# A change to a kernel

A Trainium2 kernel in raw Bass. Each change is traced through the code before it is run; then its result is given, and at the end why.

## The inputs

The reference program's inputs, by name, type and shape:

~~~text
x: float32 [8, 128, 256]
ctx_2048: float32 [8, 128, 256]
L0_attn_wq: float32 [256, 2048]
L0_attn_wk: float32 [256, 2048]
L0_attn_wv: float32 [256, 2048]
L0_attn_conv_q: float32 [4, 2048]
L0_attn_conv_k: float32 [4, 2048]
L0_attn_conv_v: float32 [4, 2048]
L0_attn_wfa: float32 [256, 128]
L0_attn_wfb: float32 [128, 16]
L0_attn_wb: float32 [256, 16]
L0_attn_wga: float32 [256, 128]
L0_attn_wgb: float32 [128, 2048]
L0_attn_a_log: float32 [16]
L0_attn_dt_bias: float32 [16]
L0_attn_o_norm_w: float32 [128]
L0_attn_wo: float32 [2048, 256]
L0_attn_ln1_w: float32 [256]
L0_attn_ln2_w: float32 [256]
L0_attn_w_gate: float32 [256, 1024]
L0_attn_w_up: float32 [256, 1024]
L0_attn_w_down: float32 [1024, 256]
L0_xattn_gamma: float32 []
L0_ffn_w_router: float32 [64, 256]
L0_ffn_w_gate: float32 [64, 256, 192]
L0_ffn_w_up: float32 [64, 256, 192]
L0_ffn_w_down: float32 [64, 192, 256]
L0_ffn_w_sh_gate: float32 [256, 192]
L0_ffn_w_sh_up: float32 [256, 192]
L0_ffn_w_sh_down: float32 [192, 256]
~~~

## The kernel

This version passes the check below. Parts that the changes do not touch are left out, as marked.

~~~python
from contextlib import ExitStack
import concourse.bass as bass
from concourse import mybir
ACT = mybir.ActivationFunctionType
ALU = mybir.AluOpType
F32 = mybir.dt.float32
BF16 = mybir.dt.bfloat16
F16 = mybir.dt.float16
U32 = mybir.dt.uint32
AX_X = mybir.AxisListType.X
P = 128
B = 8
D = 256
KD = D // P
TOK = B * P
H = 16
HALF = TOK // 2
I1 = 1024
NI = I1 // P
XH = 8
XD = P // XH
# ... lines 22 to 27 stand in the diff
GRP = P // C
NG = E // GRP
RING = 7
XG = 4
QB = 32
NQ = P // QB
LOGQ = 5
# ... lines 35 to 41 stand in the diff
HT_CONV, HT_G, HT_SB, HT = 0, 12, 12 + B, 12 + 2 * B
def constant_table(np):
    r = np.arange(P)[:, None]
    c = np.arange(P)[None, :]
    j = np.arange(QB)[None, :]
    t = np.zeros((P, NCONST), np.float32)
    def put(name, v):
        a, b = CONST[name]
        t[:, a:b] = v
    put("ident", r == c)
    put("incl", r <= c)
    put("strict", r > c)
    put("before", r < c)
    put("ylevel", np.concatenate([(((r % QB) >> (k + 1)) == (j >> (k + 1))) & ((r >> k) % 2 == 1) & ((j >> k) % 2 == 0)
                                  for k in range(1, LOGQ)], axis=1))
    put("identc", (r % QB) == j)
# ... lines 58 to 64 stand in the diff
    if not isinstance(count, int) or count > 0:
        eng.wait_ge(sem, count)
def clear_semaphores(nc, sems):
# ... lines 68 to 78 left out
class Room:
    def __init__(self, arena, start):
        self.arena, self.at = arena, start
    def take(self, *shape):
        n = 1
        for s in shape:
            n *= s
        v = self.arena[:, self.at:self.at + n]
        self.at += n
        assert self.at <= self.arena.shape[1], self.at
        if len(shape) == 2:
            v = v.rearrange("p (a b) -> p a b", b=shape[1])
        elif len(shape) == 3:
            v = v.rearrange("p (a b c) -> p a b c", b=shape[1], c=shape[2])
        elif len(shape) == 4:
            v = v.rearrange("p (a b c d) -> p a b c d", b=shape[1], c=shape[2], d=shape[3])
        return v
def halves(v):
    return v.rearrange("p b t -> p (b t)")
def build_prepare(nc, a, fixed, room, ps):
# ... lines 99 to 112 left out
    sm = room.take(6, B)
    spt, sp1, spr = room.take(2, B, H), room.take(2, B, H), room.take(2, B, H)
    cexp = room.take(4)
    consts, x0, hT, lowg, heads = fixed["consts"], fixed["x0"], fixed["hT"], fixed["lowg"], fixed["heads"]
    def const(name):
        return consts[:, CONST[name][0]:CONST[name][1]]
    hps = ps[:, 0:2 * TOK].rearrange("p (k n) -> p k n", k=KD)
    tps = ps[:, 4 * HALF:4 * HALF + 3 * 64].rearrange("p (j r) -> p j r", j=3)
# ... lines 121 to 124 left out
    with ExitStack() as ctx:
        def sem(name):
            made.append(ctx.enter_context(nc.semaphore(name)))
            return made[-1]
# ... lines 129 to 221 left out
        def _(pe):
            pe.wait_ge(c_in, 16)
            pe.wait_ge(w_in, W_ALL)
            ident = const("ident")
# ... lines 226 to 247 left out
def build_delta(nc, a, fixed, room, ps, wo, wo_in):
    consts, hT, lowg, heads, o_all = fixed["consts"], fixed["hT"], fixed["lowg"], fixed["heads"], fixed["o_all"]
# ... lines 250 to 253 left out
    def const(name):
        return consts[:, CONST[name][0]:CONST[name][1]]
# ... lines 256 to 261 left out
    ident, incl = const("ident"), const("incl")
# ... lines 263 to 274 left out
    rest = room.take(B, P)
# ... lines 276 to 296 left out
    def bank(v, n):
        return v[:, n * HB:(n + 1) * HB, :]
# ... lines 299 to 301 left out
    with ExitStack() as ctx:
        def sem(name):
            made.append(ctx.enter_context(nc.semaphore(name)))
            return made[-1]
# ... lines 306 to 344 left out
            def body(h, par, front, middle, solve, tail):
                f, s = h + 1, h - 1
                if front and more(f + 1):
                    sp.wait_ge(kproj_done, f + 1)
                    sp.nop(nofuse=True)
                    load(wk, "wk", f + 1, wk_in)
                    sp.wait_ge(qproj_done, f + 1)
                    sp.nop(nofuse=True)
                    load(wq, "wq", f + 1, wq_in)
                if middle and more(h + 1):
                    sp.wait_ge(vproj_done, h + 1)
                    sp.nop(nofuse=True)
                    load(wv, "wv", h + 1, wv_in)
                if solve and more(s + 1):
                    sp.wait_ge(gproj_done, s + 1)
                    sp.nop(nofuse=True)
                    load_gate(s + 1)
# ... lines 362 to 368 left out
        def _(pe):
# ... lines 370 to 383 left out
            def tiles(dst, lhs, rhs):
                for b in range(B):
                    for q in range(NQ):
                        s = slice(q * QB, (q + 1) * QB)
                        last = nc.tensor.matmul(dst[s, b, :], lhs[s, b, :], rhs[s, b, :], start=True, stop=True,
                                                tile_position=(q * QB, q * QB))
                return last
            def pairs(dst, dq, lhs, rhs, lq):
                for b in range(B):
                    for q in (0, 2):
                        i, o = slice((lq + q) * QB, (lq + q + 1) * QB), slice((dq + q) * QB, (dq + q + 1) * QB)
                        last = nc.tensor.matmul(dst[o, b, :], lhs[i, b, :], rhs[i, b, :], start=True, stop=True,
                                                tile_position=((lq + q) * QB, (dq + q) * QB))
                return last
            def body(h, par, front, middle, solve, tail):
# ... lines 399 to 488 left out
                def some(n):
# ... lines 490 to 896 left out
                    nc.gpsimd.tensor_tensor(gm, dec, over_b(const("before"), P), ALU.mult).then_inc(strict_made, 1)
# ... lines 898 to 911 left out
def build_mlp(nc, a, fixed, room, ps, wo, wo_in):
    consts, x0, o_all, x1 = fixed["consts"], fixed["x0"], fixed["o_all"], fixed["x1"]
    ident = consts[:, CONST["ident"][0]:CONST["ident"][1]]
# ... lines 915 to 923 left out
    sg = [room.take(TOK) for _ in range(2)]
    ln2 = room.take(KD)
    ms, rms = room.take(B), room.take(B)
    tmp = room.take(B)
    with ExitStack() as ctx:
        def sem(name):
            return ctx.enter_context(nc.semaphore(name))
# ... lines 931 to 933 left out
        gate_done, up_done, sg_made, m_made = sem("gate_done"), sem("up_done"), sem("sg_made"), sem("m_made")
# ... lines 935 to 987 left out
        def _(dve):
            for b in range(B):
                if b % 2 == 0:
                    dve.wait_ge(oproj_done, b // 2 + 1)
                nc.vector.tensor_tensor(xa[:, b, :], x0[:, b, :], tok_cols(b), ALU.add).then_inc(xa_made, 1)
# ... lines 993 to 995 left out
            for c in range(NI):
                dve.wait_ge(sg_made, c + 1)
                dve.wait_ge(up_done, c + 1)
                nc.vector.tensor_tensor(mT[:, c, :], sg[c % 2], up_ps(c), ALU.mult).then_inc(m_made, 1)
# ... lines 1000 to 1005 left out
        def _(act):
# ... lines 1007 to 1013 left out
            for k in range(KD):
                nc.scalar.activation(h2T[:, k, :], hps[:, k, :], ACT.Copy, scale=ln2[:, k:k + 1]).then_inc(h2T_made, 1)
            for c in range(NI):
                act.wait_ge(gate_done, c + 1)
                if c >= 2:
                    act.wait_ge(m_made, c - 1)
                nc.scalar.activation(sg[c % 2], gate_ps(c), ACT.Silu).then_inc(sg_made, 1)
        @block.gpsimd
        def _(pool):
            pool.wait_ge(ms_made, B)
            nc.gpsimd.tensor_scalar(tmp, ms, 1.0 / D, 1e-6, ALU.mult, ALU.add).then_inc(pool_step, 1)
            pool.wait_ge(pool_step, 1)
            nc.gpsimd.tensor_tensor(rms, tmp, fixed["mhalf"].broadcast_to([P, B]), ALU.pow).then_inc(rms_made, 1)
            pool.wait_ge(x_in, 48)
            nc.gpsimd.tensor_tensor(xr, xr, xa, ALU.add).then_inc(xr_made, 1)
def layernorm_stats(nc, dve, pool_like, x, stats, mv, done, step):
    for b in range(B):
        nc.vector.bn_stats(stats[:, b, :], x[:, b, :]).then_inc(step, 1)
    for b in range(B):
        dve.wait_ge(step, b + 1)
        nc.vector.bn_aggr(mv[:, b, :], stats[:, b, :]).then_inc(done, 1)
def gate_up_loads(sp, a, ring, g, slot, arrived):
    wgu = ring["wgu"][slot]
    for j, name in enumerate(("e_gate", "e_up")):
        sp.dma_start(wgu[:, j].rearrange("p e k n -> p e (k n)"),
                     a[name].rearrange("(g e) (p k) n -> g p e (k n)", e=GRP, k=KD)[g]).then_inc(arrived, 16)
def down_load(sp, a, ring, g, slot, arrived):
    wd = ring["wd"][slot]
# ... lines 1042 to 1048 stand in the diff
    NJ = XH // 2
    yq = room.take(B, D)
    stats, mv = room.take(B, 6), room.take(B, 2)
# ... lines 1052 to 1054 left out
    cb = fixed["ctx"]
    cm = [room.take(XH, D) for _ in range(2)]
    cT = [room.take(2, XH, XD + 1) for _ in range(2)]
# ... lines 1058 to 1064 stand in the diff
        return ps[:, i * HALF:(i + 1) * HALF]
    res_ps = bank(4)[:, 0:2 * XH * (XD + 1)].rearrange("p (q h c) -> p q h c", q=2, h=XH)
    cT_ps = bank(5)[:, 0:2 * P].rearrange("p (l h c) -> p l h c", l=2, h=XH)
    rT_ps = bank(6)[:, 0:D]
    NU = NJ * 2
    with ExitStack() as ctx:
        def sem(name):
            return ctx.enter_context(nc.semaphore(name))
        stat_step, stat_made, r_step, r_made, yq_made = sem("xstat_step"), sem("xstat_made"), sem("xr_step"), sem("xr_made"), sem("yq_made")
        gam_in, cb_in, yb_made, cm_made = sem("gam_in"), [sem("ctx_first_in"), sem("ctx_rest_in")], sem("yb_made"), sem("cm_made")
# ... lines 1075 to 1081 stand in the diff
        def sequences(eng, body):
            body(0, 0, False)
            body(1, 1, False)
# ... lines 1085 to 1090 left out
        def _(sp):
            sp.dma_start(gam, a["gamma"].partition_broadcast(P)).then_inc(gam_in, 16)
            rows = a["ctx"].rearrange("b p l -> p b l")
            sp.dma_start(cb[:, 0:2, :], rows[:, 0:2, :]).then_inc(cb_in[0], 16)
            sp.dma_start(cb[:, 2:B, :], rows[:, 2:B, :]).then_inc(cb_in[1], 16)
# ... lines 1096 to 1109 stand in the diff
            nc.gpsimd.tensor_scalar(r1, mv[:, :, 1], 1e-5, None, ALU.add).then_inc(r_step, 1)
            pool.wait_ge(r_step, 1)
            nc.gpsimd.tensor_tensor(r2, r1, mhalf.broadcast_to([P, B]), ALU.pow).then_inc(r_step, 1)
            pool.wait_ge(r_step, 2)
            nc.gpsimd.tensor_scalar(r3, r2, XD ** -0.5, None, ALU.mult).then_inc(r_made, 1)
            def body(b, par):
                if not (isinstance(b, int) and b < 2):
                    pool.wait_ge(s_done, NU * b - NU)
                pool.wait_ge(yq_made, B)
                pool.nop(nofuse=True)
                nc.gpsimd.tensor_copy(yb[par], yq[:, b, :]).then_inc(yb_made, 1)
                pool.wait_ge(ctx_in(b), 16)
                pool.nop(nofuse=True)
                for n in range(2):
                    hs = slice(n * XH // 2, (n + 1) * XH // 2)
                    nc.gpsimd.tensor_tensor(cm[par][:, hs, :], cb[:, b, :].unsqueeze(1).broadcast_to([P, XH // 2, D]),
                                            headmask[:, hs].unsqueeze(2).broadcast_to([P, XH // 2, D]), ALU.mult).then_inc(cm_made, 1)
# ... lines 1127 to 1173 left out
            def body(b, par, last_one):
                for un in range(NU):
                    transposes(b, un)
                    if un + 2 < NU:
                        scores(b, par, un + 2)
                    elif not last_one:
                        if un + 2 == NU:
                            start(b + 1, 1 - par)
                        scores(b + 1, 1 - par, un + 2 - NU)
                    if un:
                        values(b, par, un - 1)
                    elif not (isinstance(b, int) and b == 0):
                        values(b - 1, 1 - par, NU - 1)
                    if un == 1 and not (isinstance(b, int) and b == 0):
                        result_T(b - 1)
                    if un == NU // 2 and not last_one:
                        ctx_T(b + 1, 1 - par)
# ... lines 1191 to 1199 left out
        def _(dve):
# ... lines 1201 to 1222 left out
            def divide(b):
                dve.wait_ge(res_done, NU * b + NU)
                need(dve, rT_done, b)
                nc.vector.reciprocal(rec, res_ps[:, :, :, XD:XD + 1]).then_inc(rec_made, 1)
                dve.wait_ge(rec_made, b + 1)
                nc.vector.tensor_tensor(ret, res_ps[:, :, :, 0:XD], rec.broadcast_to([P, 2, XH, XD]), ALU.mult).then_inc(ret_made, 1)
            def add(b):
                dve.wait_ge(rT_done, b + 1)
                nc.vector.scalar_tensor_tensor(x1[:, b, :], rT_ps, gam, x1[:, b, :], ALU.mult, ALU.add).then_inc(x2_made, 1)
            def body(b, par, last_one):
                started = not (isinstance(b, int) and b == 0)
                for un in range(NU):
                    copy_T(b, un)
                    if un + 2 < NU:
                        maxima(b, un + 2)
                    elif not last_one:
                        maxima(b + 1, un + 2 - NU)
                    if un == 0 and started:
                        divide(b - 1)
                    if un == 2 and started:
                        add(b - 1)
                    if un == NU // 2 and not last_one:
                        copy_ctx(b + 1, 1 - par)
# ... lines 1246 to 1253 left out
            def body(b, par):
                for un in range(NU):
                    act.wait_ge(max_made, NU * b + un + 1)
                    need(act, pT_done, NU * b + un - 1)
                    for o in range(2):
                        last = nc.scalar.activation(pr[un % 2][:, o, :], bank(un % 2)[:, o * D:(o + 1) * D], ACT.Exp,
                                                    bias=nmax[:, un % 2, o:o + 1])
                    last.then_inc(exp_made, 1)
# ... lines 1262 to 1265 left out
                body(i * 2 + 1, 1)
def build_route(nc, a, fixed, room, ps, scratch):
    consts, x2, mhalf = fixed["consts"], fixed["x1"], fixed["mhalf"]
# ... lines 1269 to 1320 stand in the diff
            for k in range(KD):
                last = nc.tensor.transpose(wps[:, k, :], wr[0:E, k * P:(k + 1) * P], ident[0:E, 0:E])
            last.then_inc(wrT_done, 1)
            for b in range(B):
                pe.wait_ge(xf_made, b + 1)
                for k in range(KD):
                    last = nc.tensor.transpose(hps[:, k, b * P:(b + 1) * P], xf[:, b, k * P:(k + 1) * P], ident)
            last.then_inc(xfT_done, 1)
            pe.wait_ge(wrT_made, 1)
            pe.wait_ge(xfT_made, KD)
            for b in range(B):
                for k in range(KD):
# ... lines 1333 to 1347 stand in the diff
                for b2 in range(b + 1):
# ... lines 1349 to 1357 stand in the diff
                                            wsd[0:IH, c, :], start=(c == 0), stop=(c == 1))
            last.then_inc(sh_done, 1)
        @block.scalar
        def _(act):
            nc.scalar.activation(onesb, const("ones"), ACT.Copy).then_inc(cvt, 1)
            nc.scalar.activation(beforeb, const("before"), ACT.Copy).then_inc(cvt, 1)
            act.wait_ge(wrT_done, 1)
            nc.scalar.activation(wrT, wps, ACT.Copy).then_inc(wrT_made, 1)
            act.wait_ge(xfT_done, 1)
            for k in range(KD):
# ... lines 1368 to 1373 stand in the diff
                    act.wait_ge(sh_m_made, 1)
                nc.scalar.activation(ssg[0:IH], ps[0:IH, 0:TOK], ACT.Silu).then_inc(sh_sg_made, 1)
        @block.vector
        def _(dve):
            n = [0]
            def then(ins):
                n[0] += 1
                ins.then_inc(step, 1)
                dve.wait_ge(step, n[0])
            layernorm_stats(nc, dve, None, x2, stats, mv, stat_made, stat_step)
            dve.wait_ge(r_step, 2)
            for b in range(B):
                nc.vector.tensor_scalar(xf[:, b, :], x2[:, b, :], mv[:, b, 0:1], r2[:, b:b + 1],
                                        ALU.subtract, ALU.mult).then_inc(xf_made, 1)
            dve.wait_ge(lg_done, 1)
            then(nc.vector.tensor_copy(lg, lps))
            for b in range(B):
# ... lines 1391 to 1571 stand in the diff
    "x": "x", "ctx": "ctx_2048", "wq": "L0_attn_wq", "wk": "L0_attn_wk", "wv": "L0_attn_wv", "conv_q": "L0_attn_conv_q",
    "conv_k": "L0_attn_conv_k", "conv_v": "L0_attn_conv_v", "wfa": "L0_attn_wfa", "wfb": "L0_attn_wfb", "wb": "L0_attn_wb",
# ... lines 1574 to 1579 left out
ARENA = 53200
def decoder_kernel(nc, a, out, scratch):
    with ExitStack() as ctx:
        arena = ctx.enter_context(nc.sbuf_tensor("arena", [P, ARENA], F32))
        psum = ctx.enter_context(nc.psum_tensor("psum", [P, 8 * HALF], F32))
        wo_in = ctx.enter_context(nc.semaphore("wo_in"))
        ring_in = [ctx.enter_context(nc.semaphore(f"ring_in{i}")) for i in range(RING)]
        ps = psum[:, :]
        base = Room(arena, 0)
        fixed = {"consts": base.take(NCONST), "mhalf": base.take(1), "onw": base.take(1), "x0": base.take(B, D)}
# ... lines 1590 to 1595 left out
        clear_semaphores(nc, build_prepare(nc, a, fixed, prep, ps))
        fixed["o_all"] = base.take(H, TOK)
        split = (KD + 1) * TOK // D
        wo = [Room(arena, low).take(split, D), Room(arena, ARENA - (H - split) * D).take(H - split, D)]
        clear_semaphores(nc, build_delta(nc, a, fixed, base, ps, wo, wo_in))
        assert base.at <= ARENA - (H - split) * D
        fixed["x1"] = Room(arena, low).take(B, D)
        build_mlp(nc, a, fixed, Room(arena, after_prepare + H * TOK), ps, wo, wo_in)
        rest = Room(arena, low + B * D)
        ring = {"wgu": [], "wd": []}
# ... lines 1606 to 1617 stand in the diff
    import numpy as np
    import concourse.bacc as bacc
    from concourse.bass_utils import run_bass_kernel_spmd
    nc = bacc.Bacc("TRN2", target_bir_lowering=False, num_devices=1)
    arrays, a = {}, {}
    for name, full in NAMES.items():
        v = np.ascontiguousarray(inputs[full])
        if v.ndim == 0:
# ... lines 1626 to 1636 stand in the diff
~~~

## The check

Each version is built for the chip and then run in the instruction-level simulator with its race detector on. The run must end, and the outputs must be finite and agree with the reference within bounds. A version can fail by a data race, a semaphore race, a deadlock, NaN or inf, wrong values, a read of memory that it has not written, or a refusal by the build. The simulator fills memory that was never written with NaN and refuses most reads of bytes that still belong to an earlier tile.

## Change 1, to the kernel above

~~~diff
--- before.py
+++ after.py
@@ -22,6 +22,7 @@
 E = 64
 K4 = 4
 C = 32
+ROW = D + E
 SLOTS = E * C
 I2 = 192
 IH = I2 // 2
@@ -35,7 +36,8 @@
 CONST = {}
 _at = 0
 for _name, _n in (("ident", P), ("incl", P), ("strict", P), ("ylevel", (LOGQ - 1) * QB), ("identc", QB), ("level0", QB),
-                  ("diag", P), ("ones", P), ("iota", E), ("before", P), ("headmask", XH)):
+                  ("diag", P), ("ones", P), ("iota", E), ("before", P), ("headmask", XH),
+                  ("ranks", C), ("place", 1), ("batch", B), ("quarter", GRP)):
     CONST[_name] = (_at, _at + _n)
     _at += _n
 NCONST = _at
@@ -58,7 +60,11 @@
     put("level0", ((r % QB) // 2 == j // 2) & (j % 2 == 1) & (r % 2 == 0))
     put("diag", r // QB == c // QB)
     put("ones", 1.0)
-    put("iota", np.arange(E)[None, :])
+    put("iota", np.arange(E).reshape(NG, GRP).T.reshape(1, E))
+    put("ranks", np.arange(C)[None, :])
+    put("place", r + 1)
+    put("batch", np.arange(B)[None, :])
+    put("quarter", r // C == np.arange(GRP)[None, :])
     put("headmask", r // XD == np.arange(XH)[None, :])
     return t
 def need(eng, sem, count):
@@ -1042,7 +1048,7 @@
     sp.dma_start(wd[0:IH].rearrange("p e c n -> p e (c n)"),
                  a["e_down"].rearrange("(g e) (p c) n -> g p e (c n)", e=GRP, c=2)[g]).then_inc(arrived, 16)
 LOADS = 3 * 16
-def build_cross(nc, a, fixed, room, ps, ring, ring_in, scratch):
+def build_cross(nc, a, fixed, room, ps, ring, ring_in):
     consts, x1, mhalf = fixed["consts"], fixed["x1"], fixed["mhalf"]
     ident = consts[:, CONST["ident"][0]:CONST["ident"][1]]
     headmask = consts[:, CONST["headmask"][0]:CONST["headmask"][1]]
@@ -1058,7 +1064,6 @@
     pr = [room.take(2, D) for _ in range(2)]
     prT = [room.take(2, 2, P) for _ in range(2)]
     nmax = room.take(2, 2)
-    zeros = room.take(D)
     ret = room.take(2, XH, XD)
     rec = room.take(2, XH, 1)
     def bank(i):
@@ -1075,7 +1080,6 @@
         cT_done, cT_made, ones_made = sem("cT_done"), sem("cT_made"), sem("cT_ones_made")
         s_done, max_made, exp_made, pT_done, pT_made, res_done = sem("score_done"), sem("max_made"), sem("xexp_made"), sem("pT_done"), sem("pT_made"), sem("res_done")
         rec_made, ret_made, rT_done, x2_made = sem("rec_made"), sem("ret_made"), sem("rT_done"), sem("x2_made")
-        zeros_made, zeros_out = sem("zeros_made"), sem("zeros_out")
         block = ctx.enter_context(nc.Block())
         def ctx_in(b):
             return cb_in[0] if isinstance(b, int) and b < 2 else cb_in[1]
@@ -1096,14 +1100,8 @@
             for g in range(RING):
                 gate_up_loads(sp, a, ring, g, g, ring_in[g])
                 down_load(sp, a, ring, g, g, ring_in[g])
-            sp.wait_ge(zeros_made, 1)
-            sp.dma_start(scratch["rows"].rearrange("(g p) d -> p g d", p=P),
-                         zeros.unsqueeze(1).broadcast_to([P, SLOTS // P, D])).then_inc(zeros_out, 16)
-            sp.dma_start(scratch["results"][SLOTS:SLOTS + 1], zeros[0:1]).then_inc(zeros_out, 16)
-            sp.wait_ge(zeros_out, 32)
         @block.gpsimd
         def _(pool):
-            nc.gpsimd.memset(zeros, 0.0).then_inc(zeros_made, 1)
             for par in range(2):
                 nc.gpsimd.memset(cT[par][:, :, :, XD:XD + 1], 1.0).then_inc(ones_made, 1)
             pool.wait_ge(stat_made, B)
@@ -1269,52 +1267,68 @@
     def const(name):
         return consts[:, CONST[name][0]:CONST[name][1]]
     ident = const("ident")
+    idf32, idx = fixed["idf"], fixed["idx"]
+    xfT = fixed["xfT"]
     xf = room.take(B, D)
-    xfT = fixed["xfT"]
-    wr = room.take(D)
     wrT = room.take(KD, E)
     stats, mv = room.take(B, 6), room.take(B, 2)
     r1, r2 = room.take(B), room.take(B)
     lg = room.take(B, E)
     top = room.take(B, 8)
-    idx = room.take(B, 8).bitcast(U32)
-    idf = room.take(B, K4)
+    choice = room.take(B, 8).bitcast(U32)
+    cf = room.take(B, K4)
     ex = room.take(B, K4)
     sm = room.take(B, 1)
-    oh = [room.take(B, E) for _ in range(K4)]
-    tmp = [room.take(B, E) for _ in range(2)]
-    m2 = tmp
+    wfull = room.take(B, E)
+    oh = [room.take(B, E // 2).bitcast(BF16) for _ in range(K4)]
+    m2 = [room.take(B, E // 2).bitcast(BF16) for _ in range(2)]
     mb = room.take(B, E // 2).bitcast(BF16)
     onesb = room.take(P // 2).bitcast(BF16)
     beforeb = room.take(P // 2).bitcast(BF16)
+    tmp = [room.take(B, E) for _ in range(2)]
+    mf = tmp[0]
+    wr = tmp[1].rearrange("p b e -> p (b e)")[:, 0:D]
     pos = room.take(K4, B)
-    val, sl, sf = room.take(K4, B), room.take(K4, B), room.take(K4, B)
-    wtok, slots = fixed["wtok"], fixed["slots"]
+    ohp = [room.take(B, C // 2).bitcast(BF16) for _ in range(K4)]
+    both = room.take(2, TOK)
+    who = [both.rearrange("p c n -> p (c n)")[:, j * B * E:(j + 1) * B * E].bitcast(BF16).rearrange("p (f n) -> p f n", f=2)
+           for j in range(K4)]
     wsg = room.take(KD, I2)
     wsu = room.take(KD, I2)
     wsd = room.take(2, D)
     ssg = room.take(TOK)
-    smT = room.take(2, TOK)
+    smT = both
     with ExitStack() as ctx:
         def sem(name):
             return ctx.enter_context(nc.semaphore(name))
         wr_in, stat_step, stat_made, r_step, xf_made = sem("wr_in"), sem("rstat_step"), sem("rstat_made"), sem("rr_step"), sem("xf_made")
         wrT_done, wrT_made, xfT_done, xfT_made, lg_done = sem("wrT_done"), sem("wrT_made"), sem("xfT_done"), sem("xfT_made"), sem("lg_done")
-        step, ex_in, ex_made, m_made, pos_done, slots_made = sem("route_step"), sem("ex_in"), sem("rexp_made"), sem("choice_made"), sem("pos_done"), sem("slots_made")
+        step, ex_in, ex_made, m_made, pos_done = sem("route_step"), sem("ex_in"), sem("rexp_made"), sem("choice_made"), sem("pos_done")
+        oh_made, who_made, ohp_made, table_done, wfull_made = sem("one_hot_made"), sem("who_made"), sem("ohp_made"), sem("table_done"), sem("wfull_made")
         rows_out, cvt, ws_in = sem("rows_out"), sem("bf16_made"), sem("ws_in")
-        sh_gate_done, sh_up_done, sh_sg_made, sh_m_made, sh_done, base_made = (
-            sem("sh_gate_done"), sem("sh_up_done"), sem("sh_sg_made"), sem("sh_m_made"), sem("sh_done"), sem("base_made"))
+        sh_gate_done, sh_up_done, sh_sg_made, sh_m_made, sh_done = (
+            sem("sh_gate_done"), sem("sh_up_done"), sem("sh_sg_made"), sem("sh_m_made"), sem("sh_done"))
+        idx_made, wexp_in, wexp_made = sem("idx_made"), sem("wexp_in"), sem("wexp_made")
         block = ctx.enter_context(nc.Block())
         hps = ps[:, 0:2 * TOK].rearrange("p (k n) -> p k n", k=KD)
         wps = ps[:, 4 * HALF:4 * HALF + KD * E].rearrange("p (k e) -> p k e", k=KD)
         lps = ps[:, 5 * HALF:6 * HALF].rearrange("p (b e) -> p b e", b=B)
         pps = ps[:, 6 * HALF:7 * HALF].rearrange("p (b e) -> p b e", b=B)
+        tps = ps[:, 7 * HALF:7 * HALF + 2 * NG].rearrange("p (f g) -> p f g", f=2)
+        rows = scratch["rows"][1:TOK + 1].rearrange("(b t) c -> t b c", t=P)
         @block.sync
         def _(sp):
             sp.dma_start(wr[0:E], a["w_router"]).then_inc(wr_in, 16)
             for dst, name in ((wsg, "sh_gate"), (wsu, "sh_up")):
                 sp.dma_start(dst, a[name].rearrange("(k p) n -> p k n", p=P)).then_inc(ws_in, 16)
             sp.dma_start(wsd[0:IH], a["sh_down"].rearrange("(c p) n -> p c n", p=IH)).then_inc(ws_in, 16)
+            sp.dma_start(scratch["rows"][0:1], a["tokens"][TOK:TOK + ROW].rearrange("(o c) -> o c", o=1)).then_inc(rows_out, 16)
+            sp.wait_ge(xf_made, B)
+            sp.dma_start(rows[:, :, 0:D], xf).then_inc(rows_out, 16)
+            sp.wait_ge(wfull_made, 1)
+            with nc.allow_non_contiguous_dma(reason="64 weights per token"):
+                sp.dma_start(rows[:, :, D:ROW], wfull).then_inc(rows_out, 16)
+            sp.wait_ge(rows_out, 48)
         @block.tensor
         def _(pe):
             pe.wait_ge(wr_in, 16)
@@ -1333,15 +1347,15 @@
                     last = nc.tensor.matmul(lps[:, b, :], xfT[:, k, b * P:(b + 1) * P], wrT[:, k, :],
                                             start=(k == 0), stop=(k == KD - 1))
             last.then_inc(lg_done, 1)
-            def shared(c):
-                for w, dst, done in ((wsg, ps[:, 0:TOK], sh_gate_done), (wsu, ps[:, TOK:2 * TOK], sh_up_done)):
-                    for n in range(2):
-                        for k in range(KD):
-                            last = nc.tensor.matmul(dst[0:IH, n * HALF:(n + 1) * HALF], w[:, k, c * IH:(c + 1) * IH],
-                                                    xfT[:, k, n * HALF:(n + 1) * HALF], start=(k == 0), stop=(k == KD - 1))
-                    last.then_inc(done, 1)
+            def shared(c, w, dst, done):
+                for n in range(2):
+                    for k in range(KD):
+                        last = nc.tensor.matmul(dst[0:IH, n * HALF:(n + 1) * HALF], w[:, k, c * IH:(c + 1) * IH],
+                                                xfT[:, k, n * HALF:(n + 1) * HALF], start=(k == 0), stop=(k == KD - 1))
+                last.then_inc(done, 1)
             pe.wait_ge(ws_in, 48)
-            shared(0)
+            shared(0, wsg, ps[:, 0:TOK], sh_gate_done)
+            shared(0, wsu, ps[:, TOK:2 * TOK], sh_up_done)
             pe.wait_ge(m_made, 1)
             pe.wait_ge(cvt, 2)
             for b in range(B):
@@ -1349,9 +1363,22 @@
                     last = nc.tensor.matmul(pps[:, b, :], beforeb if b2 == b else onesb, mb[:, b2, :],
                                             start=(b2 == 0), stop=(b2 == b))
             last.then_inc(pos_done, 1)
+            pe.wait_ge(who_made, K4)
+            for j in range(K4):
+                pe.wait_ge(ohp_made, j + 1)
+                for b in range(B):
+                    for q in range(GRP):
+                        first, final = j == 0 and b == 0, j == K4 - 1 and b == B - 1
+                        last = nc.tensor.matmul(tps[q * C:(q + 1) * C], ohp[j][:, b, :],
+                                                who[j].rearrange("p f (b q g) -> p f b q g", b=B, q=GRP)[:, :, b, q, :],
+                                                start=first, stop=final, tile_position=(0, q * C))
+            last.then_inc(table_done, 1)
+            pe.wait_ge(sh_sg_made, 1)
+            shared(1, wsg, ps[:, 0:TOK], sh_gate_done)
             pe.wait_ge(sh_m_made, 1)
-            shared(1)
+            shared(1, wsu, ps[:, TOK:2 * TOK], sh_up_done)
             pe.wait_ge(sh_m_made, 2)
+            pe.wait_ge(idx_made, 2)
             for b in range(B):
                 for c in range(2):
                     last = nc.tensor.matmul(ps[:, 2 * TOK + b * D:2 * TOK + (b + 1) * D], smT[0:IH, c, b * P:(b + 1) * P],
@@ -1368,6 +1395,8 @@
                 nc.scalar.activation(xfT[:, k, :], hps[:, k, :], ACT.Copy).then_inc(xfT_made, 1)
             act.wait_ge(ex_in, 1)
             nc.scalar.activation(ex, ex, ACT.Exp).then_inc(ex_made, 1)
+            act.wait_ge(wexp_in, 1)
+            nc.scalar.activation(wfull, wfull, ACT.Exp).then_inc(wexp_made, 1)
             for c in range(2):
                 act.wait_ge(sh_gate_done, c + 1)
                 if c:
@@ -1391,181 +1420,223 @@
                 last = nc.vector.max(top[:, b, :], lg[:, b, :])
             then(last)
             for b in range(B):
-                last = nc.vector.max_index(idx[:, b, :], top[:, b, :], lg[:, b, :])
+                last = nc.vector.max_index(choice[:, b, :], top[:, b, :], lg[:, b, :])
             then(last)
             nc.vector.tensor_tensor(ex, top[:, :, 0:K4], top[:, :, 0:1].broadcast_to([P, B, K4]), ALU.subtract).then_inc(ex_in, 1)
-            then(nc.vector.tensor_copy(idf, idx[:, :, 0:K4]))
+            then(nc.vector.tensor_copy(cf, choice[:, :, 0:K4]))
             for j in range(K4):
                 last = nc.vector.tensor_tensor(oh[j], const("iota").unsqueeze(1).broadcast_to([P, B, E]),
-                                               idf[:, :, j:j + 1].broadcast_to([P, B, E]), ALU.is_equal)
-            then(last)
+                                               cf[:, :, j:j + 1].broadcast_to([P, B, E]), ALU.is_equal)
+            last.then_inc(oh_made, 1)
+            dve.wait_ge(oh_made, 1)
             nc.vector.tensor_tensor(m2[0], oh[0], oh[1], ALU.add)
             then(nc.vector.tensor_tensor(m2[1], oh[2], oh[3], ALU.add))
             nc.vector.tensor_tensor(mb, m2[0], m2[1], ALU.add).then_inc(m_made, 1)
-            dve.wait_ge(ex_made, 1)
-            then(nc.vector.tensor_reduce(sm.rearrange("p b o -> p (b o)"), ex, AX_X, ALU.add))
-            then(nc.vector.reciprocal(sm, sm))
-            nc.vector.tensor_tensor(wtok, ex, sm.broadcast_to([P, B, K4]), ALU.mult)
+            for j in range(K4):
+                nc.vector.tensor_scalar(who[j][:, 0, :], oh[j].rearrange("p b e -> p (b e)"), const("place"), None, ALU.mult)
+                nc.vector.tensor_tensor(who[j][:, 1, :].rearrange("p (b e) -> p b e", b=B), oh[j],
+                                        const("batch").unsqueeze(2).broadcast_to([P, B, E]), ALU.mult).then_inc(who_made, 1)
             dve.wait_ge(pos_done, 1)
             for j in range(K4):
                 then(nc.vector.tensor_tensor(tmp[j % 2], oh[j], pps, ALU.mult))
                 then(nc.vector.tensor_reduce(pos[:, j, :], tmp[j % 2], AX_X, ALU.add))
-            nc.vector.tensor_scalar(val, pos, float(C), None, ALU.is_lt)
-            then(nc.vector.scalar_tensor_tensor(sl, idf.rearrange("p b j -> p j b"), float(C), pos, ALU.mult, ALU.add))
-            then(nc.vector.scalar_tensor_tensor(sf, sl, float(-SLOTS), val, ALU.add, ALU.mult))
-            nc.vector.tensor_scalar(slots, sf, float(SLOTS), None, ALU.add).then_inc(slots_made, 1)
+                nc.vector.tensor_tensor(ohp[j], const("ranks").unsqueeze(1).broadcast_to([P, B, C]),
+                                        pos[:, j, :].unsqueeze(2).broadcast_to([P, B, C]), ALU.is_equal).then_inc(ohp_made, 1)
+            nc.vector.tensor_tensor(wfull, lg, top[:, :, 0:1].broadcast_to([P, B, E]), ALU.min)
+            nc.vector.tensor_tensor(mf.rearrange("p b (g r) -> p b r g", r=GRP), m2[0].rearrange("p b (r g) -> p b r g", r=GRP),
+                                    m2[1].rearrange("p b (r g) -> p b r g", r=GRP), ALU.add)
+            dve.wait_ge(ex_made, 1)
+            then(nc.vector.tensor_reduce(sm.rearrange("p b o -> p (b o)"), ex, AX_X, ALU.add))
+            nc.vector.tensor_tensor(wfull, wfull, top[:, :, 0:1].broadcast_to([P, B, E]), ALU.subtract).then_inc(wexp_in, 1)
+            then(nc.vector.reciprocal(sm, sm))
+            dve.wait_ge(wexp_made, 1)
+            then(nc.vector.tensor_tensor(mf, mf, wfull, ALU.mult))
+            nc.vector.tensor_tensor(wfull, mf, sm.broadcast_to([P, B, E]), ALU.mult).then_inc(wfull_made, 1)
+            dve.wait_ge(table_done, 1)
+            nc.vector.tensor_copy(idf32, tps[:, 0, :]).then_inc(idx_made, 1)
+            dve.wait_ge(idx_made, 1)
+            nc.vector.scalar_tensor_tensor(idf32, tps[:, 1, :], float(P), idf32, ALU.mult, ALU.add).then_inc(idx_made, 1)
+            dve.wait_ge(idx_made, 2)
+            nc.vector.tensor_copy(idx, idf32)
             for c in range(2):
                 dve.wait_ge(sh_sg_made, c + 1)
                 dve.wait_ge(sh_up_done, c + 1)
                 nc.vector.tensor_tensor(smT[0:IH, c, :], ssg[0:IH], ps[0:IH, TOK:2 * TOK], ALU.mult).then_inc(sh_m_made, 1)
             dve.wait_ge(sh_done, 1)
             nc.vector.tensor_tensor(x2.rearrange("p b d -> p (b d)"), x2.rearrange("p b d -> p (b d)"),
-                                    ps[:, 2 * TOK:4 * TOK], ALU.add).then_inc(base_made, 1)
+                                    ps[:, 2 * TOK:4 * TOK], ALU.add)
         @block.gpsimd
         def _(pool):
             pool.wait_ge(stat_made, B)
             nc.gpsimd.tensor_scalar(r1, mv[:, :, 1], 1e-5, None, ALU.add).then_inc(r_step, 1)
             pool.wait_ge(r_step, 1)
             nc.gpsimd.tensor_tensor(r2, r1, mhalf.broadcast_to([P, B]), ALU.pow).then_inc(r_step, 1)
-            pool.wait_ge(slots_made, 1)
-            for b in range(B):
-                for j in range(K4):
-                    nc.gpsimd.indirect_dma_start(
-                        scratch["rows"], bass.IndirectOffsetOnAxis(slots[:, j, b:b + 1], 0), xf[:, b, :], None,
-                        bounds_check=SLOTS - 1, oob_is_err=False).then_inc(rows_out, 16)
-            pool.wait_ge(rows_out, 16 * B * K4)
 def build_experts(nc, a, fixed, room, ps, scratch, ring, ring_in, out):
-    consts, x2, xfT, wtok, slots = fixed["consts"], fixed["x1"], fixed["xfT"], fixed["wtok"], fixed["slots"]
+    consts, x2, idf32, idx = fixed["consts"], fixed["x1"], fixed["idf"], fixed["idx"]
     ident = consts[:, CONST["ident"][0]:CONST["ident"][1]]
-    xg = room.take(NG, D)
+    quarter = consts[:, CONST["quarter"][0]:CONST["quarter"][1]]
+    PARTS = 3
+    tokens = room.take(TOK)
+    xg = room.take(NG, ROW)
     xT = [room.take(KD, P) for _ in range(2)]
     sg = [room.take(I2) for _ in range(2)]
     gu = [room.take(I2) for _ in range(2)]
     guT = [room.take(2, P) for _ in range(2)]
-    y = [room.take(D) for _ in range(2)]
-    yg = [room.take(K4, D) for _ in range(4)]
-    acc = [fixed["acc"], x2]
+    yw, yr = [room.take(D) for _ in range(2)], [room.take(D) for _ in range(2)]
+    yp = [room.take(PARTS, D // 2).bitcast(BF16) for _ in range(2)]
+    back = [room.take(TOK // 2).bitcast(BF16) for _ in range(2)]
+    wsel = [room.take(GRP) for _ in range(2)]
+    wslot = room.take(NG)
+    total = fixed["acc"]
     def bank(i):
         return ps[:, i * HALF:(i + 1) * HALF]
+    acc = ps[:, 4 * HALF:8 * HALF].rearrange("p (b d) -> p b d", b=B)
     with ExitStack() as ctx:
         def sem(name):
             return ctx.enter_context(nc.semaphore(name))
-        xg_in = [sem(f"xg_in{i}") for i in range(NG // XG)]
+        xg_in = [sem(f"xg_in{i}") for i in range(NG)]
         xT_done, xT_made, gu_done, sg_made, gu_made = sem("xT_done"), sem("xT_made"), sem("gu_done"), sem("esg_made"), sem("gu_made")
-        guT_done, guT_made, y_done, y_made = sem("guT_done"), sem("guT_made"), sem("y_done"), sem("y_made")
-        y_out = [sem(f"y_out{i}") for i in range(2)]
-        yg_in = [sem(f"yg_in{i}") for i in range(4)]
-        acc_step, out_done = sem("acc_step"), sem("out_done")
+        guT_done, guT_made, y_done = sem("guT_done"), sem("guT_made"), sem("y_done")
+        wsel_made, w_made, yw_made, y1_made, yr_made, y2_made, y3_made = (
+            sem("wsel_made"), sem("w_made"), sem("yw_made"), sem("y1_made"), sem("yr_made"), sem("y2_made"), sem("y3_made"))
+        tokens_in, back_made, acc_done, total_made, out_done = (
+            sem("tokens_in"), sem("back_made"), sem("acc_done"), sem("total_made"), sem("out_done"))
         block = ctx.enter_context(nc.Block())
-        def groups(body):
-            for g in range(-1, NG):
-                body(g, g >= 0, g + 1 < NG)
         @block.sync
         def _(sp):
-            rows = scratch["rows"].rearrange("(q g p) d -> q p g d", p=P, g=XG)
-            for q in range(NG // XG):
-                sp.dma_start(xg[:, q * XG:(q + 1) * XG, :], rows[q]).then_inc(xg_in[q], 16)
+            sp.dma_start(tokens, a["tokens"][0:TOK].partition_broadcast(P)).then_inc(tokens_in, 16)
             for g in range(RING, NG):
                 slot = g % RING
                 sp.wait_ge(gu_done, g - RING + 1)
-                sp.nop(nofuse=True)
                 gate_up_loads(sp, a, ring, g, slot, ring_in[slot])
                 sp.wait_ge(y_done, g - RING + 1)
-                sp.nop(nofuse=True)
                 down_load(sp, a, ring, g, slot, ring_in[slot])
         @block.tensor
         def _(pe):
-            def body(g, back, front):
-                f, s, fs = g + 1, g % RING, (g + 1) % RING
-                par, fpar = g % 2, (g + 1) % 2
-                if front:
-                    pe.wait_ge(xg_in[f // XG], 16)
-                    need(pe, xT_made, f - 1)
+            def tokens_T(g):
+                pe.wait_ge(xg_in[g], 16)
+                need(pe, xT_made, g)
+                for k in range(KD):
+                    last = nc.tensor.transpose(bank(0)[:, k * P:(k + 1) * P],
+                                               xg[:, g, 0:D].rearrange("p (c k) -> p k c", k=KD)[:, k, :], ident)
+                last.then_inc(xT_done, 1)
+            def gate_up(g):
+                s = g % RING
+                pe.wait_ge(xT_made, g + 1)
+                pe.wait_ge(ring_in[s], LOADS * turn(g, RING))
+                need(pe, gu_made, g)
+                for e in range(GRP):
                     for k in range(KD):
-                        last = nc.tensor.transpose(bank(fpar)[:, k * P:(k + 1) * P],
-                                                   xg[:, f, :].rearrange("p (c k) -> p k c", k=KD)[:, k, :], ident)
-                    last.then_inc(xT_done, 1)
-                if back:
-                    pe.wait_ge(gu_made, g + 1)
+                        last = nc.tensor.matmul(bank(1)[e * C:(e + 1) * C, 0:2 * I2].rearrange("p (j n) -> p j n", j=2),
+                                                xT[g % 2][:, k, e * C:(e + 1) * C], ring["wgu"][s][:, :, e, k, :],
+                                                start=(k == 0), stop=(k == KD - 1))
+                last.then_inc(gu_done, 1)
+            def hidden_T(g):
+                pe.wait_ge(gu_made, g + 1)
+                need(pe, guT_made, g)
+                for c in range(2):
+                    last = nc.tensor.transpose(bank(2)[0:IH, c * P:(c + 1) * P],
+                                               gu[g % 2].rearrange("p (i c) -> p c i", c=2)[:, c, :], ident)
+                last.then_inc(guT_done, 1)
+            def down(g):
+                s = g % RING
+                pe.wait_ge(guT_made, g + 1)
+                need(pe, yw_made, g)
+                need(pe, y1_made, g)
+                for e in range(GRP):
                     for c in range(2):
-                        last = nc.tensor.transpose(bank(4 + par)[0:IH, c * P:(c + 1) * P],
-                                                   gu[par].rearrange("p (i c) -> p c i", c=2)[:, c, :], ident)
-                    last.then_inc(guT_done, 1)
-                if front:
-                    pe.wait_ge(xT_made, f + 1)
-                    pe.wait_ge(ring_in[fs], LOADS * turn(f, RING))
-                    need(pe, gu_made, f - 1)
-                    for e in range(GRP):
-                        for k in range(KD):
-                            last = nc.tensor.matmul(bank(2 + fpar)[e * C:(e + 1) * C, 0:2 * I2].rearrange("p (j n) -> p j n", j=2),
-                                                    xT[fpar][:, k, e * C:(e + 1) * C], ring["wgu"][fs][:, :, e, k, :], start=(k == 0), stop=(k == KD - 1))
-                    last.then_inc(gu_done, 1)
-                if back:
-                    pe.wait_ge(guT_made, g + 1)
-                    need(pe, y_made, g)
-                    for e in range(GRP):
-                        for c in range(2):
-                            last = nc.tensor.matmul(bank(6 + par)[e * C:(e + 1) * C, 0:D], guT[par][0:IH, c, e * C:(e + 1) * C],
-                                                    ring["wd"][s][0:IH, e, c, :], start=(c == 0), stop=(c == 1))
-                    last.then_inc(y_done, 1)
-            groups(body)
+                        last = nc.tensor.matmul(bank(3)[e * C:(e + 1) * C, 0:D], guT[g % 2][0:IH, c, e * C:(e + 1) * C],
+                                                ring["wd"][s][0:IH, e, c, :], start=(c == 0), stop=(c == 1))
+                last.then_inc(y_done, 1)
+            def combine(g, some):
+                if some[0] == 0:
+                    pe.wait_ge(back_made, g + 1)
+                    pe.wait_ge(y3_made, g + 1)
+                for b in some:
+                    for p in range(PARTS):
+                        last = nc.tensor.matmul(acc[:, b, :], back[g % 2][:, b * P:(b + 1) * P], yp[g % 2][:, p, :],
+                                                start=(g == 0 and p == 0 and b % 2 == 0), stop=(g == NG - 1 and p == PARTS - 1 and b % 2 == 1))
+                if some[-1] == B - 1:
+                    last.then_inc(acc_done, 1)
+            tokens_T(0)
+            gate_up(0)
+            for g in range(NG):
+                if g + 1 < NG:
+                    tokens_T(g + 1)
+                if g:
+                    combine(g - 1, (0, 1, 2))
+                hidden_T(g)
+                if g + 1 < NG:
+                    gate_up(g + 1)
+                down(g)
+                if g:
+                    combine(g - 1, (3, 4, 5, 6, 7))
+            combine(NG - 1, tuple(range(B)))
         @block.scalar
         def _(act):
-            def body(g, back, front):
-                f = g + 1
-                par, fpar = g % 2, (g + 1) % 2
-                if front:
-                    act.wait_ge(gu_done, f + 1)
-                    need(act, gu_made, f - 1)
-                    nc.scalar.activation(sg[fpar], bank(2 + fpar)[:, 0:I2], ACT.Silu).then_inc(sg_made, 1)
-                if back:
-                    act.wait_ge(y_done, g + 1)
-                    if not (isinstance(g, int) and g < 2):
-                        act.wait_ge(y_out[par], 16 * turn(g, 2) - 16)
-                    nc.scalar.activation(y[par], bank(6 + par)[:, 0:D], ACT.Copy).then_inc(y_made, 1)
-                    act.wait_ge(y_made, g + 1)
-                    act.dma_start(scratch["results"][0:SLOTS].rearrange("(g p) d -> g p d", p=P)[g], y[par]).then_inc(y_out[par], 16)
-            groups(body)
-            for b in range(B):
-                act.wait_ge(acc_step, K4 * (b + 1))
-                act.dma_start(out[b], acc[(K4 - 1) % 2][:, b, :]).then_inc(out_done, 16)
-            act.wait_ge(out_done, 16 * B)
+            def gate(g):
+                act.wait_ge(gu_done, g + 1)
+                need(act, gu_made, g - 1)
+                nc.scalar.activation(sg[g % 2], bank(1)[:, 0:I2], ACT.Silu).then_inc(sg_made, 1)
+            gate(0)
+            for g in range(NG):
+                if g + 1 < NG:
+                    gate(g + 1)
+                act.wait_ge(y_done, g + 1)
+                act.wait_ge(w_made, g + 1)
+                need(act, y3_made, g - 1)
+                nc.scalar.activation(yw[g % 2], bank(3)[:, 0:D], ACT.Copy, scale=wslot[:, g:g + 1]).then_inc(yw_made, 1)
+                need(act, acc_done, g - 1)
+                nc.scalar.activation(yp[g % 2][:, 0, :], bank(3)[:, 0:D], ACT.Copy, scale=wslot[:, g:g + 1]).then_inc(y1_made, 1)
+                act.wait_ge(yr_made, g + 1)
+                nc.scalar.activation(yp[g % 2][:, 1, :], yr[g % 2], ACT.Copy).then_inc(y2_made, 1)
+            for b in range(0, B, 2):
+                act.wait_ge(total_made, b // 2 + 1)
+                act.dma_start(out.rearrange("b t d -> t b d")[:, b:b + 2, :], total[:, b:b + 2, :]).then_inc(out_done, 16)
+            act.wait_ge(out_done, 16 * (B // 2))
         @block.vector
         def _(dve):
-            def body(g, back, front):
-                f = g + 1
-                par, fpar = g % 2, (g + 1) % 2
-                if front:
-                    dve.wait_ge(xT_done, f + 1)
-                    need(dve, gu_done, f - 1)
-                    nc.vector.tensor_copy(xT[fpar].rearrange("p k c -> p (k c)"), bank(fpar)[:, 0:D]).then_inc(xT_made, 1)
-                if back:
-                    dve.wait_ge(guT_done, g + 1)
-                    nc.vector.tensor_copy(guT[par][0:IH].rearrange("p c n -> p (c n)"), bank(4 + par)[0:IH, 0:2 * P]).then_inc(guT_made, 1)
-                if front:
-                    dve.wait_ge(sg_made, f + 1)
-                    need(dve, guT_done, f - 1)
-                    nc.vector.tensor_tensor(gu[fpar], sg[fpar], bank(2 + fpar)[:, I2:2 * I2], ALU.mult).then_inc(gu_made, 1)
-            groups(body)
-            for b in range(B):
-                dve.wait_ge(yg_in[b % 4], 16 * K4 * (b // 4 + 1))
-                for j in range(K4):
-                    if j:
-                        dve.wait_ge(acc_step, K4 * b + j)
-                    nc.vector.scalar_tensor_tensor(acc[j % 2][:, b, :],
-                                                   yg[b % 4][:, j, :], wtok[:, b, j:j + 1], acc[(j + 1) % 2][:, b, :],
-                                                   ALU.mult, ALU.add).then_inc(acc_step, 1)
+            def token_copy(g):
+                dve.wait_ge(xT_done, g + 1)
+                need(dve, gu_done, g - 1)
+                nc.vector.tensor_copy(xT[g % 2].rearrange("p k c -> p (k c)"), bank(0)[:, 0:D]).then_inc(xT_made, 1)
+            def weights(g):
+                nc.vector.tensor_tensor(wsel[g % 2], xg[:, g, D + GRP * g:D + GRP * (g + 1)], quarter, ALU.mult).then_inc(wsel_made, 1)
+                dve.wait_ge(wsel_made, g + 1)
+                nc.vector.tensor_reduce(wslot[:, g:g + 1], wsel[g % 2], AX_X, ALU.add).then_inc(w_made, 1)
+            def hidden(g):
+                dve.wait_ge(sg_made, g + 1)
+                need(dve, guT_done, g - 1)
+                nc.vector.tensor_tensor(gu[g % 2], sg[g % 2], bank(1)[:, I2:2 * I2], ALU.mult).then_inc(gu_made, 1)
+            token_copy(0)
+            weights(0)
+            hidden(0)
+            dve.wait_ge(tokens_in, 16)
+            for g in range(NG):
+                if g + 1 < NG:
+                    token_copy(g + 1)
+                    weights(g + 1)
+                dve.wait_ge(guT_done, g + 1)
+                need(dve, y_done, g - 1)
+                nc.vector.tensor_copy(guT[g % 2][0:IH].rearrange("p c n -> p (c n)"), bank(2)[0:IH, 0:2 * P]).then_inc(guT_made, 1)
+                need(dve, acc_done, g - 1)
+                nc.vector.tensor_scalar(back[g % 2], tokens, idf32[:, g:g + 1], None, ALU.is_equal).then_inc(back_made, 1)
+                if g + 1 < NG:
+                    hidden(g + 1)
+                dve.wait_ge(yw_made, g + 1)
+                dve.wait_ge(y1_made, g + 1)
+                need(dve, y2_made, g - 1)
+                nc.vector.tensor_tensor(yr[g % 2], yw[g % 2], yp[g % 2][:, 0, :], ALU.subtract).then_inc(yr_made, 1)
+                dve.wait_ge(y2_made, g + 1)
+                nc.vector.tensor_tensor(yp[g % 2][:, 2, :], yr[g % 2], yp[g % 2][:, 1, :], ALU.subtract).then_inc(y3_made, 1)
+            dve.wait_ge(acc_done, NG)
+            for b in range(0, B, 2):
+                nc.vector.tensor_tensor(total[:, b:b + 2, :], x2[:, b:b + 2, :], acc[:, b:b + 2, :], ALU.add).then_inc(total_made, 1)
         @block.gpsimd
         def _(pool):
-            for par in range(2):
-                pool.wait_ge(y_out[par], 16 * (NG // 2))
-            for b in range(B):
-                if b >= 4:
-                    pool.wait_ge(acc_step, K4 * (b - 3))
-                for j in range(K4):
-                    nc.gpsimd.indirect_dma_start(yg[b % 4][:, j, :], None, scratch["results"],
-                                                 bass.IndirectOffsetOnAxis(slots[:, j, b:b + 1], 0),
-                                                 bounds_check=SLOTS, oob_is_err=True).then_inc(yg_in[b % 4], 16)
+            for g in range(NG):
+                nc.gpsimd.indirect_dma_start(xg[:, g, :], None, scratch["rows"], bass.IndirectOffsetOnAxis(idx[:, g:g + 1], 0),
+                                             bounds_check=TOK, oob_is_err=True).then_inc(xg_in[g], 16)
 def turn(g, n):
     return g // n + 1
 NAMES = {
@@ -1606,12 +1677,12 @@
         for _ in range(RING):
             ring["wgu"].append(rest.take(2, GRP, KD, I2))
             ring["wd"].append(rest.take(GRP, 2, D))
-        fixed["wtok"] = rest.take(B, K4)
-        fixed["slots"] = rest.take(K4, B).bitcast(U32)
+        fixed["idf"] = rest.take(NG)
+        fixed["idx"] = rest.take(NG).bitcast(U32)
         fixed["xfT"] = Room(arena, low - B * D).take(KD, TOK)
         fixed["acc"] = Room(arena, low - B * D).take(B, D)
         fixed["ctx"] = Room(arena, low - B * D).take(B, D)
-        build_cross(nc, a, fixed, Room(arena, rest.at), ps, ring, ring_in, scratch)
+        build_cross(nc, a, fixed, Room(arena, rest.at), ps, ring, ring_in)
         build_route(nc, a, fixed, Room(arena, rest.at), ps, scratch)
         build_experts(nc, a, fixed, Room(arena, rest.at), ps, scratch, ring, ring_in, out)
 def kernel(**inputs):
@@ -1626,11 +1697,11 @@
             v = v.reshape(1)
         arrays["in_" + name] = v
     arrays["in_consts"] = constant_table(np)
+    arrays["in_tokens"] = np.concatenate([np.arange(1, TOK + 1), np.zeros(ROW)]).astype(np.float32)
     for key, v in arrays.items():
         a[key[3:]] = nc.dram_tensor(key, v.shape, mybir.dt.from_np(v.dtype), kind="ExternalInput").ap()
     out = nc.dram_tensor("out", (B, P, D), F32, kind="ExternalOutput").ap()
-    scratch = {"rows": nc.dram_tensor("rows", (SLOTS, D), F32, kind="Internal").ap(),
-               "results": nc.dram_tensor("results", (SLOTS + 1, D), F32, kind="Internal").ap()}
+    scratch = {"rows": nc.dram_tensor("rows", (TOK + 1, ROW), F32, kind="Internal").ap()}
     decoder_kernel(nc, a, out, scratch)
     got = run_bass_kernel_spmd(nc, [arrays], core_ids=[0])
     return got.results[0]["out"]
~~~

### Trace

1. The diff, in order.
 - `ROW = D + E` = 320. `CONST` gains ranks 32, place 1, batch 8 and quarter 4, so 45 words. `iota` is permuted.
 - `build_cross` loses `zeros`, its memset, two DMAs, `zeros_made` and `zeros_out`.
 - `build_route`: new buffers `wfull`, `ohp`, `both`/`who`, bf16 `oh` and `m2`, and aliases `wr`, `mf`, `smT`. `tps` is in bank 7. There are three row writes to `scratch["rows"]`, and `shared` is split.
 - `build_experts`: per-group gathers, banks 0-3 for work, banks 4-7 as `acc`, and a one-hot combine.
 - The driver adds `in_tokens` of 1344 floats, `rows` of (1025, 320), and `idf`/`idx` of 16 words each.

2. Do the removed cross lines leave a wait behind? The waits on `zeros_made` and `zeros_out` go with their increments. Nothing printed afterwards uses `results`.

3. Space in route, in words: xf 2048, wrT 128, stats/mv/r1/r2 80, lg 512, top through sm 200, wfull 512, oh 1024, m2 512, mb 256, onesb/beforeb 128, tmp 1024, pos 32, ohp 512, both 2048, wsg/wsu/wsd 1280, ssg 1024. The sum is 11320.
 Experts: 1024 + 5120 + 512 + 384 + 384 + 512 + 1024 + 768 + 1024 + 8 + 16 = 10776.
 The ring is 7 × 5120 = 35840. If `low` follows consts (1077), two singles and x0, it is 3127. Then 3127 + 2048 + 35840 + 32 + 11320 = 52367 words, or 209468 bytes against 212800, leaving 3332. The line setting `low` is left out, as is the total of delta, whose base rises by 45 words.

4. Do the indices mean the right thing? `iota` column q*16+g holds expert 4g+q. `oh` columns are therefore (q g), and `who` splits them as (b q g). A chosen token gives place t+1 and batch b. `idf32` = 128b + t + 1, which is its row in `rows[1:TOK+1]` under "(b t)". An empty slot sums to 0, the zero row. All factors (≤128, ≤7, 1) are exact in bf16, and the sums are fp32. A rank of 32 or more matches no `ranks` value, so that token is dropped as before.

5. The `tps` accumulation: `start` holds only at j=0, b=0, once per q, and each q writes its own quadrant. The Trainium skill's PSUM page says that `first_mm` clears the bank only in the quadrants written. The start for q=1 therefore leaves q=0 intact, and 31 more matmuls add in each quadrant. One matmul covers all 32 columns. The stops come at j=3, b=7.

6. The aliases in route. `wr` = `tmp[1]`: PE reads it before `wrT_done`, and DVE writes `tmp[1]` only after `pos_done`, far later on PE. `mf` = `tmp[0]`: its last reduce (j=2) ended under `then`. `smT` over `who`: DVE passes `dve.wait_ge(table_done, 1)` before the first `smT` write, and `table_done` follows every read of `who`. These close.

7. The weights. `wfull` starts as min(lg, top), which is lg. The subtract follows the waited reduce, which was issued after the min. ACT applies Exp after `wexp_in`, and DVE waits `wexp_made`. Arguments are ≤ 0, so values are finite. `mf` is turned back into natural expert order by "(g r) -> r g", which matches `D + GRP*g` later.

8. Can route deadlock? PE needs `m_made`, `who_made` 4 and `ohp_made` 1..4, and DVE issues these before it waits `ex_made`, `wexp_made` and `table_done`. ACT meets `wexp_in` before Silu c=0; PE meets `sh_sg_made` 1 only after `table_done`. The second gate pass overwrites banks 0-1 after that Silu read them. The second up pass waits `sh_m_made` 1. The `sh_down` output covers banks 4-7, and `idx_made` 2 guards the `tps` reads. No cycle is found.

9. DRAM rows: three DMAs add 48, with a single wait at 48, so shared counting cannot pass early. Row 0 comes from tokens[1024:1344], all zeros. `xf` goes after `xf_made` 8 and `wfull` after `wfull_made`. All 1025 × 320 words are written before SP leaves the block. `idx` is copied before the `smT` instructions, whose increments PE waits for before it can finish.

10. Experts, first trips. PE: T(0), gate_up(0), T(1), hidden_T(0), gate_up(1), down(0). DVE: copy 0, weights 0, hidden 0, copy 1, weights 1, guT 0, back 0, hidden 1, then `yw_made` 1. Hidden 1 needs `sg_made` 2, from gate_up(1), which needs `xT_made` 2 and `gu_made` 1; both are already issued. ACT then needs `y_done` 1 from down(0), which needs `guT_made` 1.
 At g=1, combine(0) needs `back_made` 1 and `y3_made` 1, both free of later PE work.
 At g=2, DVE's `back[0]` and ACT's `yp[0]` need `acc_done` 1, which the end of PE's g=1 gives.
 At g=15 no front remains, and combine(15) needs `y3_made` 16. This runs through.

11. Reuse at a middle g=8.
 - Bank 0 waits `xT_made` 8, bank 1 `gu_made` 8, bank 2 `guT_made` 8, bank 3 `yw_made` 8 and `y1_made` 8.
 - `xT` waits `gu_done` 7, `sg` `gu_made` 7, `gu` `guT_done` 7 and `guT` `y_done` 7.
 - `yw` waits `y3_made` 7, `yr` `y2_made` 7, and `yp`/`back` `acc_done` 7.
 Each names the end of group 6, or of group 7 for single banks. DVE reads `xg` in `weights(g)` after `xT_done` g+1, which follows PE's `xg_in[g]`.

12. Ring: gate_up(7) wants 96 on slot 0. SP loads it after `gu_done` 1 and `y_done` 1, both earlier in PE order. Group 14 wants 144, and its loads begin after `gu_done` 8, by when 96 had arrived. Removing the nops leaves the waits in front of the DMAs.

13. `acc` flags: is b=1 wrong without a start? b=0, p=0 clears all of bank 4's bits across four quadrants. b=1 then finds clear bits at columns 256-511 and overwrites. b=3 is issued in the second part of combine(0), still after b=2's start in bank 5. No later start touches these banks, so groups 1-15 add. b=0 has no stop of its own, but the skill gives stop no effect on the data. `acc` is read after `acc_done` 16.

14. Values: `yp` splits y·w into three bf16 parts, close to fp32. `back` compares tokens 1..1024 with `idf32`, and slot 0 matches none. Every two-tensor DVE instruction here has at most one PSUM input, and PSUM writes come from PE only. `total` sits over the dead `xfT`. `bounds_check=TOK` fits 1025 rows. The output DMAs cover four pairs, 64 in all.

15. Weighing: no fault appears in the printed lines. The riskiest access is the `acc` accumulation with one start per bank, closed by `start=(g == 0 and p == 0 and b % 2 == 0)` together with the b order. What remains is the unprinted delta space total and how the check treats unusual start/stop groups. The forecast is a pass.

Verdict before the run: it passes the check (chance of passing: 82 in 100).

### Result

The version passed the check. It also gave the right result on a Trainium2 chip.

## Why change 1 passed

A near version deadlocked:

~~~text
DeadlockException: Deadlock detected!
simulate(): machine quiescent with 24 timeline(s) still parked — deadlock:
  Core 0: PE waits for DVE, DVE waits for PE.
  The program has branches, so an instruction said to be still to come may never run.
  Core 0: PE is stuck at I-14625 (Matmult, kernel.py:1353): sh_m_made (Sem112) is 0 and must be >= 1. DVE I-14919 (TensorTensor, kernel.py:1462) would add 1, but comes 4 instructions after I-14912, where DVE is stuck; 1 more instruction would add to it.
  Core 0: DVE is stuck at I-14912 (TensorCopy, kernel.py:1454): table_done (Sem120) is 0 and must be >= 1. PE I-14761 (Matmult, kernel.py:1374) would add 1, but comes
~~~

From that version to this one:

~~~diff
--- before.py
+++ after.py
@@ -1364,6 +1364,4 @@
                                             start=(b2 == 0), stop=(b2 == b))
             last.then_inc(pos_done, 1)
-            pe.wait_ge(sh_m_made, 1)
-            shared(1, wsg, ps[:, 0:TOK], sh_gate_done)
             pe.wait_ge(who_made, K4)
             for j in range(K4):
@@ -1376,4 +1374,7 @@
                                                 start=first, stop=final, tile_position=(0, q * C))
             last.then_inc(table_done, 1)
+            pe.wait_ge(sh_sg_made, 1)
+            shared(1, wsg, ps[:, 0:TOK], sh_gate_done)
+            pe.wait_ge(sh_m_made, 1)
             shared(1, wsu, ps[:, TOK:2 * TOK], sh_up_done)
             pe.wait_ge(sh_m_made, 2)
@@ -1443,5 +1444,6 @@
                                         pos[:, j, :].unsqueeze(2).broadcast_to([P, B, C]), ALU.is_equal).then_inc(ohp_made, 1)
             nc.vector.tensor_tensor(wfull, lg, top[:, :, 0:1].broadcast_to([P, B, E]), ALU.min)
-            nc.vector.tensor_tensor(mf, m2[0], m2[1], ALU.add)
+            nc.vector.tensor_tensor(mf.rearrange("p b (g r) -> p b r g", r=GRP), m2[0].rearrange("p b (r g) -> p b r g", r=GRP),
+                                    m2[1].rearrange("p b (r g) -> p b r g", r=GRP), ALU.add)
             dve.wait_ge(ex_made, 1)
             then(nc.vector.tensor_reduce(sm.rearrange("p b o -> p (b o)"), ex, AX_X, ALU.add))
@@ -1554,5 +1556,5 @@
                     for p in range(PARTS):
                         last = nc.tensor.matmul(acc[:, b, :], back[g % 2][:, b * P:(b + 1) * P], yp[g % 2][:, p, :],
-                                                start=(g == 0 and p == 0 and b % 2 == 0), stop=(g == NG - 1 and p == PARTS - 1))
+                                                start=(g == 0 and p == 0 and b % 2 == 0), stop=(g == NG - 1 and p == PARTS - 1 and b % 2 == 1))
                 if some[-1] == B - 1:
                     last.then_inc(acc_done, 1)
~~~

The place most easily broken is the handshake in `build_route` between PE and DVE. DVE writes `smT`, and so raises `sh_m_made`, only after `dve.wait_ge(table_done, 1)`. It must, because `smT = both` lies over the `who` operands that PE reads for the table. PE must therefore finish the table before it waits on `sh_m_made`.

The near version put `pe.wait_ge(sh_m_made, 1)` and the second gate pass ahead of the table matmuls. Its message names both sides: PE I-14625 waits for `sh_m_made`, which DVE I-14919 would raise after I-14912; I-14912, the `TensorCopy` of `tps`, waits for `table_done`, which PE I-14761 would raise.

In the passing version `last.then_inc(table_done, 1)` comes first. The gate pass then waits only for `pe.wait_ge(sh_sg_made, 1)`, the Silu that read banks 0-1, and the up pass waits for `sh_m_made`. The deciding rule, from code and message, is that a wait cannot precede on its own queue the work its increment depends on.

The near run stopped before it could test the other two differences, the reordering into `mf` and the `stop` on odd `b`. By the code, an unpermuted `mf` would misplace the expert weights; no run shown reached a check of that.

The trace in hindsight. The forecast was right. Step 8 decided it: `who_made` 4 and `ohp_made` 1 to 4 come before DVE's wait on `table_done`, and "PE meets `sh_sg_made` 1 only after `table_done`". Step 6 gives the reason DVE must wait, the alias of `smT` over `who`. Step 7 closes the `mf` order, and step 13 takes up the `acc` flags for their effect on the data; these are the lines of the other two differences. The recount gives 11320, 10776 and 52367 words, and 3332 bytes left. Step 3 rested on left-out lines for `low` and the delta total; the pass settles that space suffices and that the build and simulator accept the unpaired start and stop flags. The last step ranks `acc` as riskiest, while the near failure lay in step 8's ordering.

To carry over. When a buffer is laid over operands that PE still reads, and its writer therefore waits for PE, check that PE issues those reads and their increment before any wait on that writer's result.
